# A change to a kernel

A Trainium2 kernel in raw Bass. Each change is traced through the code before it is run; then its result is given, and at the end why.

## The inputs

From the reference program:

~~~python
kernel_name = 'mk_gps_d1_gnn_r8_39b3cf'
~~~

The reference program's inputs, by name, type and shape:

~~~text
x: float32 [1250, 512]
src: int32 [20000]
dst: int32 [20000]
L0_gnn_W1: float32 [512, 512]
L0_gnn_b1: float32 [512]
L0_gnn_gamma: float32 [512]
L0_gnn_beta: float32 [512]
L0_gnn_W2: float32 [512, 512]
L0_gnn_b2: float32 [512]
L0_mix_Wq: float32 [512, 512]
L0_mix_bq: float32 [512]
L0_mix_Wk: float32 [512, 512]
L0_mix_bk: float32 [512]
L0_mix_Wv: float32 [512, 512]
L0_mix_bv: float32 [512]
L0_mix_Wo: float32 [512, 512]
L0_mix_bo: float32 [512]
L0_ffn_router_w: float32 [64, 512]
L0_ffn_w1: float32 [256, 512]
L0_ffn_b1: float32 [256]
L0_ffn_w2: float32 [512, 256]
L0_ffn_b2: float32 [512]
~~~

## The kernel

This version passes the check below. Parts that the changes do not touch are left out, as marked.

~~~python
from contextlib import ExitStack
import concourse.bass as bass
from concourse import mybir
F32 = mybir.dt.float32
F32R = mybir.dt.float32r
BF16 = mybir.dt.bfloat16
FP16 = mybir.dt.float16
I32 = mybir.dt.int32
U32 = mybir.dt.uint32
ALU = mybir.AluOpType
ACT = mybir.ActivationFunctionType
AX_X = mybir.AxisListType.X
P = 128
# ... lines 14 to 16 left out
        self.eng, self.sem, self.n = eng, sem, 0
# ... lines 18 to 21 left out
def gps_layer(nc, x, src, dst, W1, b1, gamma, beta, W2, b2, WqT, bq, WkT, bk, WvT, bv, WoT, bo,
              rwT, w1T, fb1, w2T, fb2, out):
    T, D = x.shape
    NB = -(-T // P)
    TP = NB * P
    LAST = T - (NB - 1) * P
    KC = D // P
    H = 8
    DH = D // H
    NPAIR = H // 2
    TILES = [(c, min(512, TP - c)) for c in range(0, TP, 512)]
    KTILES = [(c, min(512, T - c)) for c in range(0, T, 512)]
    NT = len(TILES)
    E = src.shape[0]
    EP = max(p for p in range(1, P + 1) if E % p == 0)
    EC = E // EP
    SC = 4 * P
    NSC = -(-E // SC) + NB
    NSC += NSC % 2
    NCH = 4 * NSC
    NE = rwT.shape[1]
# ... lines 43 to 45 left out
    NG = H * NB
# ... lines 47 to 51 left out
    with ExitStack() as ctx:
        def sb(name, shape, dt):
            return ctx.enter_context(nc.sbuf_tensor(name, shape, dt))
        def sem(name):
            return ctx.enter_context(nc.semaphore(name))
        ident = sb("ident", [P, P], F32)
        ones_m = sb("ones_m", [P, P], F32)
        mask_a = sb("mask_a", [P, P], F32)
        mask_b = sb("mask_b", [P, P], F32)
        head_ones = sb("head_ones", [P, P], F32)
        before = sb("before", [P, P], F32)
        iota_f = sb("iota_f", [P, P], F32)
# ... lines 64 to 69 left out
        rowsum = sb("rowsum", [P, NG], F32)
        negr = sb("negr", [P, NG], F32)
        negmax = sb("negmax", [P, 2], F32)
        dinv = sb("dinv", [P, NB], F32)
# ... lines 74 to 82 left out
        bkt_row = sb("bkt_row", [1, NSC], I32)
# ... lines 84 to 87 left out
        def at(name, kib, shape, dt):
            return nc.alloc_sbuf_tensor_at(name, shape, dt, offset=arena_base + int(kib * KIB))
# ... lines 90 to 94 left out
        X = at("X", 128, [P, NB, D], F32)
        QF = [at(f"qf{r}", 128 + 15 * r, [P, TP], F32) for r in range(2)]
# ... lines 97 to 103 left out
        e_dst = at("e_dst", 168.75, [EP, EC], I32)
        e_bkt = at("e_bkt", 169.5, [EP, EC], I32)
        e_bf = at("e_bf", 170.25, [EP, EC], F32)
        e_mask = at("e_mask", 171, [EP, EC], F32)
        e_cum = at("e_cum", 171.75, [EP, EC], F32)
        e_pos = at("e_pos", 172.5, [EP, EC], F32)
        e_tmp = at("e_tmp", 173.25, [EP, EC], I32)
        e_tot = at("e_tot", 174, [P, NB], F32)
        e_base = at("e_base", 174.125, [P, NB], F32)
        e_cnt = at("e_cnt", 174.25, [P, NB], F32)
        e_cnti = at("e_cnti", 174.375, [P, NB], I32)
        e_end = at("e_end", 174.5, [P, NB], F32)
        e_nsc = at("e_nsc", 174.625, [P, NB], F32)
        e_acc = at("e_acc", 174.75, [1, NSC], F32)
        e_fill = at("e_fill", 175, [P, NCH * 2 // 4], I32)
        QS = [at(f"qs{r}", 0 + 20 * r, [P, 2, TP], F32R) for r in range(2)]
        KS = [at(f"ks{r}", 10 + 20 * r, [P, TP], F32R) for r in range(2)]
        VS = [at(f"vs{r}", 15 + 20 * r, [P, NB, P], F32R) for r in range(2)]
        PT = [[at(f"pt{r}{'hl'[k]}", 40 + 20 * r + 10 * k, [P, NB, 2 * P], F32R) for k in range(2)] for r in range(2)]
        SN = [at(f"sn{r}", 80 + 5 * r, [P, T], F32) for r in range(2)]
# ... lines 124 to 147 stand in the diff
        W2_RAW = at("w2_raw", 42, [P, KC, D], F32)
        b2_all = at("b2_all", 50, [P, D], F32)
        ht = at("ht", 52, [P, 2, D], F32)
        H2 = [at("h2_hi", 60, [P, NB, D], F32R), at("h2_lo", 80, [P, NB, D], F32R)]
        row_junk = at("row_junk", 95, [P, TP], F32)
        XN = [at(f"xn{r}", kib, [P, D], F32) for r, kib in enumerate((36, 38, 3, 5))]
        X2T = [at("x2t_hi", 177, [P, KC, TP], F32R), at("x2t_lo", 40, [P, KC, TP], F32R)]
# ... lines 155 to 158 left out
        F2_RAW = at("f2_raw", 15, [P, FC, D], F32)
        F2 = [at("f2_hi", 19, [P, FC, D], F32R), at("f2_lo", 23, [P, FC, D], F32R)]
        fb2_all = at("fb2_all", 27, [P, D], F32)
        LG = at("LG", 100, [P, NB, NE], F32)
        EL = at("EL", 102.5, [P, NB, NE], F32)
# ... lines 164 to 166 left out
        zsum = at("zsum", 34.125, [P, NB], F32)
        l1neg = at("l1neg", 34.25, [P, NB], F32)
# ... lines 169 to 171 left out
        PS = ctx.enter_context(nc.psum_tensor("PS", [P, 8, 512], F32))
        ps_flat = PS[:, :, :].rearrange("p a b -> p (a b)")
        const_done = sem("const_done")
        x_pad = sem("x_pad")
        x_in = [sem(f"x_in{b}") for b in range(NB)]
        bias_in = sem("bias_in")
        edge_in = sem("edge_in")
# ... lines 179 to 187 left out
        etot_ready = sem("etot_ready")
        epre_ready = sem("epre_ready")
        scat_ready = sem("scat_ready")
        scat_done = sem("scat_done")
        edges_back = sem("edges_back")
# ... lines 193 to 202 left out
        h1_done = sem("h1_done")
# ... lines 204 to 207 left out
        ks_ps = sem("ks_ps")
        ks_read = sem("ks_read")
        qk_out = [sem("qk_out0"), sem("qk_out1")]
# ... lines 211 to 213 left out
        p_exp = sem("p_exp")
        p_pad = sem("p_pad")
        pt_ps = sem("pt_ps")
        pt_hi = sem("pt_hi")
        pt_lo = sem("pt_lo")
# ... lines 219 to 225 stand in the diff
        on_hi = sem("on_hi")
        on_lo = sem("on_lo")
        wo_in = sem("wo_in")
        wo_hi = sem("wo_hi")
        wo_lo = sem("wo_lo")
        xr_in = sem("xr_in")
        xr_b = sem("xr_b")
        wo_ps = sem("wo_ps")
        acc_done = sem("acc_done")
        e_ready = sem("e_ready")
# ... lines 236 to 239 left out
        ct_add = sem("ct_add")
# ... lines 241 to 243 left out
        dd_ready = sem("dd_ready")
        dr_ps = sem("dr_ps")
        dr_done = sem("dr_done")
# ... lines 247 to 271 left out
        el_done = sem("el_done")
# ... lines 273 to 283 left out
        def blk(b):
            return slice(b * P, (b + 1) * P)
# ... lines 286 to 288 left out
        def row_bcast(v):
            return v.rearrange("(a n) -> a n", a=1).to_broadcast([P, v.shape[0]])
        def w_view(w):
            return w.rearrange("(c p) n -> p c n", p=P)
        @block.sync
        def _(sp):
# ... lines 295 to 314 left out
            def load_head(h, slot):
# ... lines 316 to 321 left out
                sp.dma_start(VS[slot][:, :, :].bitcast(F32).rearrange("p b d -> p (b d)"),
                             v_dram[:, bass.ds(h, 1), :].rearrange("p a n -> p (a n)")).then_inc(stack_in[slot], 16)
            sp.wait_ge(v_lo, NB)
            sp.dma_start(v_dram, VV[:, :, :, :].bitcast(F32).rearrange("p h b d -> p h (b d)")).then_inc(v_out, 16)
            for j in range(2 * NPAIR):
                sp.wait_ge(qk_lo, NT * (j + 1))
                pr, d = j % NPAIR, (q_dram if j < NPAIR else k_dram)
                sp.dma_start(d[0, blk(pr), :], QH[j % 2][:, :].bitcast(F32)).then_inc(qk_out[j % 2], 16)
                sp.dma_start(d[1, blk(pr), :], QL[j % 2][:, :].bitcast(F32)).then_inc(qk_out[j % 2], 16)
                if j == NPAIR + 1:
                    sp.wait_ge(v_out, 16)
                    sp.wait_ge(qk_out[0], 32 * (NPAIR // 2 + 1))
                    load_head(0, 0)
                    load_head(1, 1)
            sp.wait_ge(qk_out[0], 32 * NPAIR)
            sp.wait_ge(qk_out[1], 32 * NPAIR)
            with sp.Fori(1, NPAIR) as p:
                for s in range(2):
# ... lines 340 to 351 stand in the diff
            sp.wait_ge(acc_done, NB)
            sp.dma_start(W2_RAW[:, :, :], w_view(W2)).then_inc(w2_in, 16)
            sp.dma_start(b2_all[:, :], row_bcast(b2)).then_inc(w2_in, 16)
            sp.wait_ge(h2_ps, NB)
            sp.dma_start(RW_RAW[:, :, :], w_view(rwT)).then_inc(f_in, 16)
            sp.dma_start(F1_RAW[:, :, :], w_view(w1T)).then_inc(f_in, 16)
            sp.dma_start(F2_RAW[:, :, :], w_view(w2T)).then_inc(f_in, 16)
            sp.dma_start(fb2_all[:, :], row_bcast(fb2)).then_inc(f_in, 16)
            for b in range(NB):
                n = P if b < NB - 1 else LAST
                sp.wait_ge(y_done, b + 1)
                sp.dma_start(out[b * P:b * P + n, :], ACC[0:n, b, :]).then_inc(out_done, 16)
            sp.wait_ge(out_done, 16 * NB)
        @block.gpsimd
        def _(gp):
            link = Chain(gp, pool)
            nc.gpsimd.memset(X[:, NB - 1, :], 0.0).then_inc(x_pad, 1)
# ... lines 369 to 377 left out
            link(nc.gpsimd.memset(head_ones[DH:P, DH:P], 1.0))
            nc.gpsimd.memset(ident[:, :], 0.0)
            link(nc.gpsimd.memset(before[:, :], 1.0))
            nc.gpsimd.affine_select(out=ident[:, :], in_=ident[:, :], compare_op=ALU.not_equal, fill=1.0,
                                    base=0, pattern=[[-1, P]], channel_multiplier=1)
            nc.gpsimd.affine_select(out=before[:, :], in_=before[:, :], compare_op=ALU.is_gt, fill=0.0,
                                    base=0, pattern=[[1, P]], channel_multiplier=-1)
            nc.gpsimd.iota(iota_f[:, :], pattern=[[1, P]], base=0, channel_multiplier=0,
                           allow_small_or_imprecise_dtypes=True)
            nc.gpsimd.iota(iota_h[:, :], pattern=[[1, TP]], base=0, channel_multiplier=0,
                           allow_small_or_imprecise_dtypes=True).then_inc(const_done, 1)
            gp.wait_ge(fill_out, 64)
            gp.wait_ge(scat_ready, 1)
            for c in range(EC):
# ... lines 392 to 413 stand in the diff
        def _(act):
            def xt_high(b):
                act.wait_ge(xt_ps, b + 1)
                nc.scalar.activation(XT[0][:, :, bass.ds(b * P, P)],
                                     PS[:, bass.ds(b % 2, 1), :].rearrange("p a (c t) -> p (a c) t", c=KC),
                                     ACT.Copy).then_inc(xt_hi, 1)
            def v_high(b):
                act.wait_ge(v_biased, b + 1)
                nc.scalar.activation(VV[:, :, bass.ds(b, 1), 0:DH].rearrange("p h a d -> p (h a) d"),
                                     vt[:, bass.ds(b % 2, 1), :].rearrange("p a (h d) -> p (a h) d", h=H),
                                     ACT.Copy).then_inc(v_hi, 1)
            xt_high(0)
            xt_high(1)
            for n in range(2):
                act.wait_ge(w_in[n], 16)
                nc.scalar.activation(WH[n][0][:, :, :], WRAW[n][:, :, :], ACT.Copy).then_inc(w_hi, 1)
# ... lines 430 to 434 left out
            for n in range(2):
                act.wait_ge(w_in[n + 2], 16)
                act.wait_ge((v_ps, h1_ps)[n], NB)
                nc.scalar.activation(WH[n][0][:, :, :], WRAW[n][:, :, :], ACT.Copy).then_inc(w_hi, 1)
# ... lines 439 to 441 left out
            for j in range(2 * NPAIR):
                pr = j % NPAIR
                bias = (bq_sb if j < NPAIR else bk_sb)[:, pr:pr + 1]
# ... lines 445 to 448 left out
                for t, (c0, w) in enumerate(TILES):
# ... lines 450 to 452 left out
                    nc.scalar.activation(QH[j % 2][:, c0:c0 + w], PS[:, n % 4, 0:w], ACT.Relu,
                                         bias=bias).then_inc(qk_act, 1)
            def exp_step(p, i):
# ... lines 456 to 459 left out
                nc.scalar.activation(PR[i % 2][:, 0:T], SN[i % 2][:, :], ACT.Exp, scale=-1.0,
                                     bias=negmax[:, i % 2:i % 2 + 1],
                                     accum_out=rowsum[:, bass.ds(g, 1)]).then_inc(p_exp, 1)
# ... lines 463 to 470 left out
            def out_step(p, k):
# ... lines 472 to 476 left out
                nc.scalar.activation(one(OM[keep, bass.ds(p, 1), cols]), PS[move, 6 + k % 2, 0:2 * P],
                                     ACT.Copy).then_inc(o_out, 1)
# ... lines 479 to 493 left out
            for r in range(2):
                act.wait_ge(qk_out[r], 32 * NPAIR)
            att_steps(0)
            with act.Fori(1, NPAIR) as p:
                att_steps(p)
            hi_step(NPAIR - 1, 2 * NB - 1)
            for k in range(NB - 2, NB):
# ... lines 501 to 509 stand in the diff
            def one_hot(i, par, wait=True):
                nc.scalar.activation(oh_dist[par][:, :], iota_h[:, :], ACT.Abs, scale=-1.0,
                                     bias=e_sf[:, bass.ds(i * 4 + 3, 1)]).then_inc(oh_dist_done, 1)
                act.wait_ge(oh_dist_done, i + 1)
                if wait:
                    act.wait_ge(ct_ps, i - 1)
# ... lines 516 to 521 stand in the diff
                one_hot(k * 2, 0)
                one_hot(k * 2 + 1, 1)
            act.wait_ge(ct_add, NB + NSC)
            for b in range(NB // 2):
                if b > 0:
                    act.wait_ge(deg_half, b)
                nc.scalar.activation(row_junk[:, :], CT[:, b, :], ACT.Copy, accum_out=deg[:, b:b + 1]).then_inc(deg_half, 1)
            act.wait_ge(deg_half, NB // 2)
            for b in range(NB):
                if b == NB // 2:
                    act.wait_ge(deg_dve, 1)
# ... lines 533 to 545 stand in the diff
                scale, bias = small[:, c:c + 1], small[:, KC + c:KC + c + 1]
                nc.scalar.activation(GR[0][:, c, :], G[:, c, :], ACT.Relu, scale=scale, bias=bias)
                nc.scalar.activation(G[:, c, :], G[:, c, :], ACT.Relu, scale=scale, bias=bias).then_inc(gr_relu, 1)
            act.wait_ge(g_ps, KC * NT)
            with act.Fori(0, NB) as b:
                act.wait_ge(h2_b, b + 1)
                nc.scalar.activation(one(H2[0][:, bass.ds(b, 1), :]), one(ht[:, bass.ds(b % 2, 1), :]), ACT.Copy,
                                     scale=dinv[:, bass.ds(b, 1)]).then_inc(h2_hi, 1)
            act.wait_ge(f_in, 64)
            for raw, hi in ((RW_RAW, RW[0]), (F1_RAW, F1[0]), (F2_RAW, F2[0])):
                nc.scalar.activation(hi[:, :, :], raw[:, :, :], ACT.Copy).then_inc(f_hi, 1)
            def x2t_high(b):
                act.wait_ge(x2t_ps, b + 1)
                nc.scalar.activation(X2T[0][:, :, blk(b)], PS[:, 2 + b % 2, :].rearrange("p (c t) -> p c t", c=KC),
                                     ACT.Copy).then_inc(x2t_hi, 1)
            def gelu(t, f):
                n, (c0, w) = FC * t + f, TILES[t]
                act.wait_ge(u_ps, n + 1)
                nc.scalar.activation(HF[:, f, c0:c0 + w], PS[:, (6, 7, 0)[n % 3], 0:w], ACT.Gelu,
                                     bias=fb1_sb[:, f:f + 1]).then_inc(u_gelu, 1)
                act.wait_ge(u_gelu, n + 1)
                nc.scalar.activation(HFH[0][:, f, c0:c0 + w], HF[:, f, c0:c0 + w], ACT.Copy).then_inc(u_hi, 1)
            for b in range(8):
                x2t_high(b)
            act.wait_ge(a2_ps, NB)
            gelu(0, 0)
            gelu(0, 1)
            x2t_high(8)
            x2t_high(9)
            for t in (1, 2):
# ... lines 576 to 584 stand in the diff
            link = Chain(ve, dve)
            def rsqrt(out_t, in_t, n):
                t, ti = nt_a[:, 0:n], nt_i[:, 0:n]
                link(V.tensor_scalar(ti, in_t.bitcast(I32), 1, None, ALU.logical_shift_right))
                link(V.tensor_scalar(out_t.bitcast(I32), ti, float(-0x5F3759DF), -1.0, ALU.add, ALU.mult))
                for _ in range(3):
                    link(V.scalar_tensor_tensor(t, out_t, -0.5, out_t, ALU.mult, ALU.mult))
                    link(V.tensor_tensor(t, t, in_t, ALU.mult))
                    link(V.scalar_tensor_tensor(out_t, t, 1.5, out_t, ALU.add, ALU.mult))
            def layernorm(b0, b1, src_of, dst_of, free, arrived, done):
                for b in range(b0, b1):
                    arrived(b)
                    last = V.bn_stats(ln_st[:, b, :], src_of(b))
                link(last)
                for b in range(b0, b1):
                    last = V.bn_aggr(ln_mv[:, b, :], ln_st[:, b, :])
                link(last)
                link(V.tensor_scalar(var_c[:, b0:b1], ln_mv[:, b0:b1, 1], EPS_LN, None, ALU.add))
                rsqrt(rstd[:, b0:b1], var_c[:, b0:b1], b1 - b0)
                for b in range(b0, b1):
# ... lines 605 to 624 stand in the diff
                                ALU.subtract).then_inc(w_lo, 1)
            def xt_low(b):
                ve.wait_ge(xt_hi, b + 1)
                V.tensor_tensor(XT[1][:, :, bass.ds(b * P, P)],
                                PS[:, bass.ds(b % 2, 1), :].rearrange("p a (c t) -> p (a c) t", c=KC),
                                XT[0][:, :, bass.ds(b * P, P)].bitcast(F32), ALU.subtract).then_inc(xt_lo, 1)
            def v_bias(b):
                ve.wait_ge(v_ps, b + 1)
                V.tensor_tensor(one(vt[:, bass.ds(b % 2, 1), :]), one(PS[:, bass.ds(b % 2 + 2, 1), :]), bv_all[:, :],
                                ALU.add).then_inc(v_biased, 1)
            def h1_bias(b):
                ve.wait_ge(h1_ps, b + 1)
                V.tensor_tensor(one(H1[:, bass.ds(b, 1), :]), one(PS[:, bass.ds(b % 2 + 4, 1), :]), b1_all[:, :],
                                ALU.add).then_inc(h1_done, 1)
            def v_low(b):
                ve.wait_ge(v_hi, b + 1)
                V.tensor_tensor(VV[:, :, bass.ds(b, 1), DH:P].rearrange("p h a d -> p (h a) d"),
                                vt[:, bass.ds(b % 2, 1), :].rearrange("p a (h d) -> p (a h) d", h=H),
                                VV[:, :, bass.ds(b, 1), 0:DH].rearrange("p h a d -> p (h a) d").bitcast(F32),
                                ALU.subtract).then_inc(v_lo, 1)
            xt_low(0)
# ... lines 646 to 657 stand in the diff
                h1_bias(b)
                v_low(b)
                xt_low(b + 2)
            ve.wait_ge(v_lo, NB - 3)
            v_bias(NB - 2)
            h1_bias(NB - 2)
# ... lines 664 to 670 left out
            def edge_offsets():
                ve.wait_ge(epre_ready, 1)
# ... lines 673 to 688 left out
            def edge_places():
                link(V.tensor_copy(e_tmp[:, :], e_pos[:, :]))
                link(V.tensor_scalar(pos_i[:, :], e_tmp[:, :], 2, P - 1, ALU.logical_shift_right, ALU.bitwise_and))
                link(V.tensor_scalar(pos_i[:, :], pos_i[:, :], float(NCH), None, ALU.mult))
                link(V.tensor_scalar(e_bkt[:, :], e_tmp[:, :], 9, 2, ALU.logical_shift_right, ALU.logical_shift_left))
                link(V.tensor_tensor(pos_i[:, :], pos_i[:, :], e_bkt[:, :], ALU.add))
                link(V.tensor_scalar(e_tmp[:, :], e_tmp[:, :], 3, None, ALU.bitwise_and))
                link(V.tensor_tensor(pos_i[:, :], pos_i[:, :], e_tmp[:, :], ALU.add))
                link(V.tensor_scalar(pairs[:, :, 0], e_dst[:, :], P - 1, None, ALU.bitwise_and))
                V.tensor_copy(pairs[:, :, 1], e_src[:, :]).then_inc(scat_ready, 1)
            def superchunk_offsets():
                link(V.memset(e_acc[:, :], 0.0))
                for b in range(NB):
# ... lines 702 to 708 stand in the diff
                for t, (c0, w) in enumerate(TILES):
                    n, c = NT * j + t, slice(c0, c0 + w)
                    ve.wait_ge(qk_act, n + 1)
                    V.tensor_tensor(lo[:, c], f[:, c], hi[:, c].bitcast(F32), ALU.subtract).then_inc(qk_lo, 1)
                if j == 0:
                    edge_offsets()
# ... lines 715 to 721 left out
            ve.wait_ge(ks_ps, 1)
# ... lines 723 to 727 left out
            def neg_step(p, i):
# ... lines 729 to 732 left out
                V.tensor_scalar(SN[i % 2][:, :], ps_flat[:, 0:T], negr[:, bass.ds(g, 1)], None, ALU.mult, ALU.min,
                                accum_out=negmax[:, i % 2:i % 2 + 1]).then_inc(s_neg, 1)
            def lo_step(p, i):
                g = p * (2 * NB) + i
                q = slice((i % 2) * P, (i % 2 + 1) * P)
                for part, (b0, b1) in enumerate(PARTS):
                    ve.wait_ge(pt_hi, g * 2 + (part + 1))
                    V.tensor_tensor(PT[i // 2 % 2][1][:, b0:b1, q], pt_banks(b0, b1),
                                    PT[i // 2 % 2][0][:, b0:b1, q].bitcast(F32), ALU.subtract).then_inc(pt_lo, 1)
# ... lines 742 to 748 left out
            ve.wait_ge(ks_ps, 1)
            for s in range(2):
                V.memset(PR[s][:, T:TP], 0.0).then_inc(p_pad, 1)
            att_steps(0)
            with ve.Fori(1, NPAIR) as p:
                att_steps(p)
# ... lines 755 to 793 stand in the diff
                    ve.wait_ge(ct_ps, i - 1)
                for j in range(4):
                    col = bass.ds(i * 4 + j, 1)
                    if j < 3:
                        V.tensor_scalar(OHS[4 * par + j][:, :], iota_h[:, :], e_sf[:, col], None, ALU.is_equal)
                    V.tensor_scalar(OHD[4 * par + j][:, :], iota_h[:, 0:P], e_df[:, col], None,
                                    ALU.is_equal).then_inc(oh_dve, 1)
            def add_counts(i, par):
                off = ve.value_load(bkt_row[0:1, bass.ds(i, 1)], min_val=0, max_val=(NB - 1) * TP)
                ve.wait_ge(ct_ps, i + 1)
                ve.wait_ge(ct_add, i + NB)
                V.tensor_tensor(ct_flat[:, bass.ds(off, T)], ps_flat[:, par * 2048:par * 2048 + T],
                                ct_flat[:, bass.ds(off, T)], ALU.add).then_inc(ct_add, 1)
# ... lines 807 to 833 left out
            def channel_stats(c):
# ... lines 835 to 840 left out
                for t, (c0, w) in enumerate(KTILES):
                    last = V.bn_stats(ln_st[:, t, :], G[:, c, c0:c0 + w])
# ... lines 843 to 897 left out
            def hidden_low(t):
                c0, w = TILES[t]
# ... lines 900 to 925 left out
            for b in range(NB):
                last = V.max(top8[:, b, :], LG[:, b, :])
            link(last)
            for b in range(NB):
                last = V.max_index(idx8[:, b, :], top8[:, b, :], LG[:, b, :])
# ... lines 931 to 950 left out
            ve.wait_ge(el_done, NB)
# ... lines 952 to 955 left out
            for b in range(NB):
                V.scalar_tensor_tensor(ACC[:, b, :], fb2_all[:, :], gate[:, b:b + 1], ACC[:, b, :],
                                       ALU.mult, ALU.add).then_inc(y_b, 1)
            for b in range(NB):
                ve.wait_ge(y_ps, b + 1)
                ve.wait_ge(y_b, b + 1)
                V.scalar_tensor_tensor(ACC[:, b, :], PS[:, 1 + b % 3, :], gate[:, b:b + 1], ACC[:, b, :],
                                       ALU.mult, ALU.add).then_inc(y_done, 1)
        @block.tensor
        def _(pe):
            MM = nc.tensor.matmul
            def product(out_t, pairs_t):
                steps = [(a[i], b[j]) for a, b in pairs_t for i, j in ((0, 0), (0, 1), (1, 0))]
                for s, (l, r) in enumerate(steps):
# ... lines 970 to 978 stand in the diff
                    pe.wait_ge(xt_lo, b - 1)
                for c in range(KC):
                    last = nc.tensor.transpose(PS[:, b % 2, c * P:(c + 1) * P], X[:, b, c * P:(c + 1) * P], ident[:, :])
                last.then_inc(xt_ps, 1)
            transpose_x(0)
            transpose_x(1)
            for b in range(NB):
                pe.wait_ge(xt_lo, b + 1)
                for n, (ready, used) in enumerate(((v_ps, v_biased), (h1_ps, h1_done))):
                    if b == 0:
                        pe.wait_ge(w_lo, n + 1)
                    if b >= 2:
                        pe.wait_ge(used, b - 1)
                    product(PS[:, 2 + 2 * n + b % 2, :], [([XT[l][:, c, blk(b)] for l in range(2)],
                                                           [WH[n][l][:, c, :] for l in range(2)])
# ... lines 994 to 999 stand in the diff
                for b in range(NB):
                    g = 2 * NB * (j - NPAIR) + b
                    last = MM(PS[:, 6, g:g + NB + 1:NB], QF[j % 2][:, blk(b)], head_ones[:, DH - 1:DH + 1],
                              start=True, stop=True)
                if j == 2 * NPAIR - 1:
                    last.then_inc(ks_ps, 1)
                else:
                    last.then_inc(ks_read, 1)
            for j in range(2 * NPAIR):
# ... lines 1009 to 1011 left out
                for t, (c0, w) in enumerate(TILES):
# ... lines 1013 to 1023 left out
            def scores(p, i):
# ... lines 1025 to 1029 left out
                for part in range(2):
                    for t, (c0, w) in enumerate(KTILES):
                        last = MM(PS[:, t, 0:w], QS[s][:, part, blk(i % NB)], KS[s][:, c0:c0 + w],
                                  start=part == 0, stop=part == 1)
                last.then_inc(s_ready, 1)
            def transposes(p, i):
                g = p * (2 * NB) + i
                pe.wait_ge(p_exp, g + 1)
                for part, (b0, b1) in enumerate(PARTS):
                    if not (first(p) and i == 0):
                        pe.wait_ge(pt_lo, g * 2 - (1 - part))
                    for b in range(b0, b1):
                        last = nc.tensor.transpose(PS[:, 3 + b // 4, b % 4 * P:(b % 4 + 1) * P], PR[i % 2][:, blk(b)],
                                                   ident[:, :])
                    last.then_inc(pt_ps, 1)
            def values(p, k, half):
                if half == 0:
                    pe.wait_ge(pt_lo, p * (4 * NB) + 4 * (k + 1))
                    if not (first(p) and k < 2):
                        pe.wait_ge(o_out, p * NB + k - 1)
                for b in range(half * NB // 2, (half + 1) * NB // 2):
                    for part in range(2):
                        last = MM(PS[:, 6 + k % 2, 0:2 * P], VS[k // (NB // 2)][:, b, :], PT[k % 2][part][:, b, :],
                                  start=b == 0 and part == 0, stop=b == NB - 1 and part == 1)
                if half == 1:
                    last.then_inc(av_done, 1)
# ... lines 1056 to 1066 left out
                        values(p - 1, k + NB, half)
            pe.wait_ge(p_pad, 2)
            att_steps(0)
            with pe.Fori(1, NPAIR) as p:
                att_steps(p)
            transposes(NPAIR - 1, 2 * NB - 1)
# ... lines 1073 to 1098 stand in the diff
                for j in range(4):
                    if j < 3:
                        pe.wait_ge(oh_dve, i * 4 + (j + 1))
                    else:
                        pe.wait_ge(oh_dve, i * 4 + 4)
                        pe.wait_ge(oh_act, i + 1)
                    for t, (c0, w) in enumerate(KTILES):
                        last = MM(PS[:, 4 * par + t, 0:w], OHD[4 * par + j][:, :], OHS[4 * par + j][:, c0:c0 + w],
# ... lines 1107 to 1122 stand in the diff
                    last = MM(PS[:, n % 8, 0:w], HS[l][:, b, c * P:(c + 1) * P], CTR[:, b, c0:c0 + w],
                              start=b == 0 and l == 0, stop=b == NB - 1 and l == 1)
                if b == NB - 1:
                    last.then_inc(g_ps, 1)
            for b in range(NB):
                pe.wait_ge(ct_ready, b + 1)
# ... lines 1129 to 1134 stand in the diff
                    pe.wait_ge(g_done, n - 7)
                for b in range(NB):
                    agg1(n, b)
            def h2_part(b, c):
                for k, (i, j) in enumerate(((0, 0), (0, 1), (1, 0))):
                    last = MM(PS[:, (b + 4) % 8, :], GR[i][:, c, blk(b)], W2H[j][:, c, :],
                              start=c == 0 and k == 0, stop=c == KC - 1 and k == 2)
                if c == KC - 1:
                    last.then_inc(h2_ps, 1)
            pe.wait_ge(w2_lo, 1)
            pe.wait_ge(g_done, KC * NT - 3)
# ... lines 1146 to 1149 left out
            pe.wait_ge(g_done, KC * NT)
# ... lines 1151 to 1156 left out
            def agg2(b):
# ... lines 1158 to 1161 left out
                for d in range(NB):
                    if b == 0:
                        pe.wait_ge(h2_lo, d + 1)
                    for l in range(2):
                        last = MM(PS[:, A2_BANKS[b % 4], :], CTR[:, d, blk(b)], H2[l][:, d, :],
                                  start=d == 0 and l == 0, stop=d == NB - 1 and l == 1)
                last.then_inc(a2_ps, 1)
            def transpose_x2(b):
# ... lines 1170 to 1172 left out
                for c in range(KC):
                    last = nc.tensor.transpose(PS[:, 2 + b % 2, c * P:(c + 1) * P], XN[b % 4][:, c * P:(c + 1) * P],
# ... lines 1175 to 1262 left out
~~~

## The check

Each version is built for the chip and then run in the instruction-level simulator with its race detector on. The run must end, and the outputs must be finite and agree with the reference within bounds. A version can fail by a data race, a semaphore race, a deadlock, NaN or inf, wrong values, a read of memory that it has not written, or a refusal by the build. The simulator fills memory that was never written with NaN and refuses most reads of bytes that still belong to an earlier tile. The race detector takes semaphore waits and drains, with what follows from them, as order. Queue order serves between TensorE's matmuls and transposes, except in the row-tile case below; on another engine it does not order a compute instruction's write after an earlier compute instruction's read, whatever the distance. It also counts as data races, when nothing orders them, two engines on one PSUM bank and 32-partition quadrant, reads included; two matmuls from different row tiles of one tiling mode into one bank and quadrant; and two Pool instructions in which different Q7 cores both read or both write the same 16 partitions, the cores being counted from each operand's start partition. A wait on an engine's compute instruction covers its earlier compute instructions. Most reads of SBUF or PSUM bytes last written under another tensor's name are refused, padding included.

## Change 1, to the kernel above

~~~diff
--- before.py
+++ after.py
@@ -124,24 +124,24 @@
         PR = [at(f"pr{r}", 90 + 5 * r, [P, TP], F32) for r in range(2)]
         OP = at("OP", 100, [P, NPAIR, TP], F32)
         OM = at("OM", 120, [P, NPAIR, TP], F32)
-        DG = [at(f"dg{r}", 80 + 5 * r, [P, NB, P], F32) for r in range(2)]
         ON = [at("on_hi", 40, [P, NPAIR, TP], F32R), at("on_lo", 60, [P, NPAIR, TP], F32R)]
         WO = [at("wo_hi", 0, [P, KC, D], F32R), at("wo_lo", 8, [P, KC, D], F32R)]
         WO_RAW = at("wo_raw", 140, [P, KC, D], F32)
-        XR = at("XR", 16, [P, NB, D], F32)
-        bo_all = at("bo_all", 36, [P, D], F32)
+        bo_all = at("bo_all", 148, [P, D], F32)
+        head_rows = at("head_rows", 155, [P, D], F32)
+        sums_t = at("sums_t", 80, [H, TP], F32)
         ACC = at("ACC", 157, [P, NB, D], F32)
         CT = at("CT", 105, [P, NB, TP], F32)
         CTR = at("CTR", 105, [P, NB, TP], F32R)
         OHS = [at(f"ohs{r}", 80 + 2.5 * r, [P, TP], BF16) for r in range(8)]
-        OHD = [at(f"ohd{r}", 100 + 0.25 * r, [P, P], BF16) for r in range(8)]
-        e_load = at("e_load", 102, [P, NCH, 2], I32)
-        e_df = at("e_df", 103.625, [P, NCH], F32)
+        OHD = [at(f"ohd{r}", 28 + 0.25 * r, [P, P], BF16) for r in range(8)]
+        e_load = at("e_load", 24, [P, NCH, 2], I32)
+        e_df = at("e_df", 26, [P, NCH], F32)
         oh_dist = [at(f"oh_dist{r}", 60 + 2.5 * r, [P, TP], BF16) for r in range(2)]
-        e_sf = at("e_sf", 36, [P, NCH], F32)
-        DGD = at("DGD", 16, [P, NB, P], F32)
+        e_sf = at("e_sf", 27, [P, NCH], F32)
         HS = [at("hs_hi", 60, [P, NB, D], F32R), at("hs_lo", 80, [P, NB, D], F32R)]
         G = at("G", 16, [P, KC, TP], F32)
+        roots_t = at("roots_t", 100, [1, TP], F32)
         dinv_all = at("dinv_all", 36, [P, TP], F32)
         GR = [at("gr_hi", 177, [P, KC, TP], F32R), at("gr_lo", 16, [P, KC, TP], F32R)]
         W2H = [at("w2_hi", 0, [P, KC, D], F32R), at("w2_lo", 8, [P, KC, D], F32R)]
@@ -219,7 +219,10 @@
         av_done = sem("av_done")
         o_out = sem("o_out")
         rinv_done = sem("rinv_done")
-        diag_done = sem("diag_done")
+        edges_placed = sem("edges_placed")
+        rt_ps = sem("rt_ps")
+        head_rows_done = sem("head_rows_done")
+        rt_done = sem("rt_done")
         o_sum = sem("o_sum")
         r_ps = sem("r_ps")
         on_f = sem("on_f")
@@ -340,12 +343,6 @@
                     sp.wait_ge(av_done, (p - 1) * NB + (s + 1) * (NB // 2))
                     load_head(p * 2 + s, s)
             sp.wait_ge(av_done, NG // 2)
-            sp.dma_start(WO_RAW[:, :, :], w_view(WoT)).then_inc(wo_in, 16)
-            sp.wait_ge(x_pad, 2)
-            sp.dma_start(XR[:, 0:NB - 1, :], x[0:(NB - 1) * P, :].rearrange("(b p) d -> p b d", p=P)).then_inc(xr_in, 16)
-            sp.dma_start(XR[0:LAST, NB - 1, :], x[(NB - 1) * P:T, :]).then_inc(xr_in, 16)
-            sp.dma_start(bo_all[:, :], row_bcast(bo)).then_inc(xr_in, 16)
-            sp.wait_ge(on_lo, NPAIR * NT)
             sp.wait_ge(scat_done, 16 * EC)
             sp.dma_start(e_load[:, :, :].rearrange("p c t -> p (c t)"),
                          e_dram.rearrange("(p c) t -> p (c t)", p=P)).then_inc(edges_back, 16)
@@ -392,22 +389,37 @@
                 nc.gpsimd.indirect_dma_start(
                     out=e_dram, out_offset=bass.IndirectOffsetOnAxis(ap=pos_i[:, c:c + 1], axis=0),
                     in_=pairs[:, c, :], in_offset=None).then_inc(scat_done, 16)
-            gp.wait_ge(av_done, NG // 2)
-            nc.gpsimd.memset(XR[:, NB - 1, :], 0.0).then_inc(x_pad, 1)
-            gp.wait_ge(rinv_done, 1)
-            for p in range(NPAIR):
-                gp.wait_ge(r_ps, p * NT)
-                for s in range(2):
-                    nc.gpsimd.tensor_tensor(
-                        DG[s][:, :, :], ident[:, None, :].to_broadcast([P, NB, P]),
-                        rowsum[:, p * (2 * NB) + s * NB:p * (2 * NB) + (s + 1) * NB].rearrange("p (a b) -> p a b", b=1).to_broadcast([P, NB, P]),
-                        ALU.mult).then_inc(diag_done, 1)
+            gp.wait_ge(edges_placed, 1)
+            gp.wait_ge(h1_done, NB)
+            gp.wait_ge(ks_ps, 1)
+            gp.wait_ge(qk_out[0], 32 * NPAIR)
+            gp.wait_ge(qk_out[1], 32 * NPAIR)
+            nc.gpsimd.memset(ACC[:, NB - 1, :], 0.0).then_inc(x_pad, 1)
+            gp.wait_ge(x_pad, 2)
+            gp.dma_start(ACC[:, 0:NB - 1, :], x[0:(NB - 1) * P, :].rearrange("(b p) d -> p b d", p=P)).then_inc(xr_in, 16)
+            gp.dma_start(ACC[0:LAST, NB - 1, :], x[(NB - 1) * P:T, :]).then_inc(xr_in, 16)
+            gp.dma_start(bo_all[:, :], row_bcast(bo)).then_inc(xr_in, 16)
+            gp.dma_start(WO_RAW[:, :, :], w_view(WoT)).then_inc(wo_in, 16)
+            link(nc.gpsimd.memset(head_rows[:, :], 1.0))
+            link(nc.gpsimd.affine_select(out=head_rows[:, :], in_=head_rows[:, :], compare_op=ALU.is_ge, fill=0.0,
+                                         base=0, pattern=[[1, D]], channel_multiplier=-DH))
+            nc.gpsimd.affine_select(out=head_rows[:, :], in_=head_rows[:, :], compare_op=ALU.is_ge, fill=0.0,
+                                    base=DH - 1, pattern=[[-1, D]], channel_multiplier=DH).then_inc(head_rows_done, 1)
             gp.wait_ge(xr_in, 48)
-            nc.gpsimd.tensor_tensor(XR[:, :, :], XR[:, :, :], bo_all[:, None, :].to_broadcast([P, NB, D]),
+            nc.gpsimd.tensor_tensor(ACC[:, :, :], ACC[:, :, :], bo_all[:, None, :].to_broadcast([P, NB, D]),
                                     ALU.add).then_inc(xr_b, 1)
-            gp.wait_ge(dd_ready, 1)
-            nc.gpsimd.tensor_tensor(DGD[:, :, :], ident[:, None, :].to_broadcast([P, NB, P]),
-                                    dinv[:, :, None].to_broadcast([P, NB, P]), ALU.mult).then_inc(diag_done, 1)
+            for p in range(NPAIR - 1):
+                gp.wait_ge(o_out, NB * (p + 1))
+                nc.gpsimd.tensor_tensor(OP[:, p, :], OP[:, p, :], OM[:, p, :], ALU.add).then_inc(o_sum, 1)
+            gp.wait_ge(wo_lo, 1)
+            gp.wait_ge(xr_b, 1)
+            nc.gpsimd.memset(CT[:, 7:NB, :], 0.0)
+            gp.wait_ge(o_sum, NPAIR)
+            nc.gpsimd.memset(CT[:, 3:7, :], 0.0)
+            gp.wait_ge(on_lo, NPAIR * NT)
+            link(nc.gpsimd.memset(CT[:, 0:3, :], 0.0))
+            for b in range(NB):
+                nc.gpsimd.tensor_copy(CT[:, b, b * P:(b + 1) * P], ident[:, :]).then_inc(ct_add, 1)
         def one(ap3):
             return ap3.rearrange("p a d -> p (a d)")
         @block.scalar
@@ -501,9 +513,12 @@
                 out_step(NPAIR - 1, k)
             act.wait_ge(wo_in, 16)
             nc.scalar.activation(WO[0][:, :, :], WO_RAW[:, :, :], ACT.Copy).then_inc(wo_hi, 1)
-            for p in range(NPAIR):
-                for t, (c0, w) in enumerate(TILES):
-                    act.wait_ge(on_f, NT * p + t + 1)
+            act.wait_ge(rt_ps, 1)
+            nc.scalar.activation(sums_t[:, :], ps_flat[0:H, 3 * 512:3 * 512 + TP], ACT.Copy).then_inc(rt_done, 1)
+            act.wait_ge(av_done, NG // 2)
+            for t, (c0, w) in enumerate(TILES):
+                for p in range(NPAIR):
+                    act.wait_ge(on_f, NPAIR * t + p + 1)
                     nc.scalar.activation(ON[0][:, p, c0:c0 + w], OP[:, p, c0:c0 + w], ACT.Copy).then_inc(on_hi, 1)
             act.wait_ge(w2_in, 32)
             nc.scalar.activation(W2H[0][:, :, :], W2_RAW[:, :, :], ACT.Copy).then_inc(w2_hi, 1)
@@ -516,6 +531,7 @@
                 nc.scalar.activation(OHS[4 * par + 3][:, :], oh_dist[par][:, :], ACT.Relu, scale=-1.0,
                                      bias=ones_m[:, 0:1]).then_inc(oh_act, 1)
             act.wait_ge(e_ready, 1)
+            act.wait_ge(wo_ps, NB)
             one_hot(0, 0, wait=False)
             one_hot(1, 1, wait=False)
             with act.Fori(1, NSC // 2) as k:
@@ -533,13 +549,16 @@
                 nc.scalar.activation(CTR[:, b, :], CT[:, b, :], ACT.Copy).then_inc(ct_ready, 1)
                 if b == 1:
                     act.wait_ge(dd_ready, 1)
+                    act.wait_ge(rt_ps, 2)
+                    nc.scalar.activation(roots_t[:, :], ps_flat[0:1, 5 * 512:5 * 512 + TP], ACT.Copy).then_inc(rt_done, 1)
                 if b >= 1:
                     nc.scalar.activation(HS[0][:, b - 1, :], H1[:, b - 1, :], ACT.Copy,
                                          scale=dinv[:, b - 1:b]).then_inc(hs_hi, 1)
+                if 3 <= b < 3 + NT:
+                    c0, w = TILES[b - 3]
+                    act.wait_ge(dr_ps, b - 2)
+                    nc.scalar.activation(dinv_all[:, c0:c0 + w], PS[:, 6 + (b - 3) % 2, 0:w], ACT.Copy).then_inc(dr_done, 1)
             nc.scalar.activation(HS[0][:, NB - 1, :], H1[:, NB - 1, :], ACT.Copy, scale=dinv[:, NB - 1:NB]).then_inc(hs_hi, 1)
-            for t, (c0, w) in enumerate(TILES):
-                act.wait_ge(dr_ps, t + 1)
-                nc.scalar.activation(dinv_all[:, c0:c0 + w], PS[:, 6 + t % 2, 0:w], ACT.Copy).then_inc(dr_done, 1)
             act.wait_ge(hs_lo, NB)
             for c in range(KC):
                 act.wait_ge(bn_done, max(c, 1))
@@ -576,9 +595,9 @@
                 for f in range(FC):
                     gelu(t, f)
             act.wait_ge(top_done, 1)
-            with act.Fori(0, NB) as b:
-                nc.scalar.activation(one(EL[:, bass.ds(b, 1), :]), one(LG[:, bass.ds(b, 1), :]), ACT.Exp,
-                                     bias=l1neg[:, bass.ds(b, 1)], accum_out=zsum[:, bass.ds(b, 1)]).then_inc(el_done, 1)
+            for b in range(NB):
+                nc.scalar.activation(EL[:, b, :], LG[:, b, :], ACT.Exp, bias=l1neg[:, b:b + 1],
+                                     accum_out=zsum[:, b:b + 1]).then_inc(el_done, 1)
         @block.vector
         def _(ve):
             V = nc.vector
@@ -605,20 +624,11 @@
                     free(b)
                     V.tensor_scalar(dst_of(b), src_of(b), ln_mv[:, b, 0:1], rstd[:, b:b + 1],
                                     ALU.subtract, ALU.mult).then_inc(done, 1)
-            ve.wait_ge(edge_in, 32)
-            ve.wait_ge(const_done, 1)
-            link(V.tensor_scalar(e_bkt[:, :], e_dst[:, :], 7, None, ALU.logical_shift_right))
-            link(V.tensor_copy(e_bf[:, :], e_bkt[:, :]))
-            def bucket_total(b):
-                V.tensor_scalar(e_mask[:, :], e_bf[:, :], iota_f[0:EP, bass.ds(b, 1)], None, ALU.is_equal, ALU.add,
-                                accum_out=e_tot[0:EP, bass.ds(b, 1)]).then_inc(etot_ready, 1)
-            bucket_total(0)
-            with ve.Fori(1, NB) as b:
-                ve.wait_ge(etot_ready, b)
-                bucket_total(b)
-            for b0, b1 in ((0, 2), (2, 6), (6, NB)):
+            def layernorm_1(b0, b1):
                 layernorm(b0, b1, lambda b: X[:, b, :], lambda b: X[:, b, :], lambda b: None,
                           lambda b: ve.wait_ge(x_in[b], 16), xn_ready)
+            layernorm_1(0, 2)
+            layernorm_1(2, 6)
             def weight_low(n):
                 ve.wait_ge(w_hi, n + 1)
                 V.tensor_tensor(WH[n % 2][1][:, :, :], WRAW[n % 2][:, :, :], WH[n % 2][0][:, :, :].bitcast(F32),
@@ -646,12 +656,24 @@
             xt_low(1)
             weight_low(0)
             weight_low(1)
+            layernorm_1(6, NB)
+            ve.wait_ge(edge_in, 32)
+            ve.wait_ge(const_done, 1)
+            link(V.tensor_scalar(e_bkt[:, :], e_dst[:, :], 7, None, ALU.logical_shift_right))
+            link(V.tensor_copy(e_bf[:, :], e_bkt[:, :]))
+            def bucket_total(b):
+                V.tensor_scalar(e_mask[:, :], e_bf[:, :], iota_f[0:EP, b:b + 1], None, ALU.is_equal, ALU.add,
+                                accum_out=e_tot[0:EP, b:b + 1]).then_inc(etot_ready, 1)
             ve.wait_ge(bias_in, 16 * 7)
             for b in range(2):
                 v_bias(b)
                 h1_bias(b)
                 v_low(b)
                 xt_low(b + 2)
+                for e in range(b * NB // 2, (b + 1) * NB // 2):
+                    if e > 0:
+                        ve.wait_ge(etot_ready, e)
+                    bucket_total(e)
             with ve.Fori(2, NB - 2) as b:
                 ve.wait_ge(v_lo, b - 1)
                 v_bias(b)
@@ -702,7 +724,8 @@
                     link(V.scalar_tensor_tensor(e_acc[:, :], iota_f[0:1, 0:NSC], e_end[0:1, b:b + 1], e_acc[:, :],
                                                 ALU.is_ge, ALU.add))
                 link(V.tensor_scalar(e_acc[:, :], e_acc[:, :], float(NB - 1), float(TP), ALU.min, ALU.mult))
-                link(V.tensor_copy(bkt_row[:, :], e_acc[:, :]))
+                V.tensor_copy(bkt_row[:, :], e_acc[:, :]).then_inc(edges_placed, 1)
+                ve.wait_ge(edges_placed, 1)
             EDGE_J = (NB + 1) // 2
             for j in range(2 * NPAIR):
                 f, hi, lo = QF[j % 2], QH[j % 2], QL[j % 2]
@@ -755,39 +778,38 @@
             lo_step(NPAIR - 1, 2 * NB - 1)
             ve.wait_ge(p_exp, NG)
             V.reciprocal(rowsum[:, :], rowsum[:, :]).then_inc(rinv_done, 1)
-            ve.wait_ge(wo_hi, 1)
-            V.tensor_tensor(WO[1][:, :, :], WO_RAW[:, :, :], WO[0][:, :, :].bitcast(F32), ALU.subtract).then_inc(wo_lo, 1)
             ve.wait_ge(o_out, NG // 2)
-            for p in range(NPAIR):
-                V.tensor_tensor(OP[:, p, :], OP[:, p, :], OM[:, p, :], ALU.add).then_inc(o_sum, 1)
-            for p in range(NPAIR):
-                for t, (c0, w) in enumerate(TILES):
-                    n, c = NT * p + t, slice(c0, c0 + w)
-                    ve.wait_ge(r_ps, n + 1)
-                    ve.wait_ge(o_sum, p + 1)
-                    V.tensor_tensor(OP[:, p, c], PS[:, n % 4, 0:w], OP[:, p, c], ALU.mult).then_inc(on_f, 1)
-                    if n > 0:
-                        pp, (cc, ww) = (n - 1) // NT, TILES[(n - 1) % NT]
-                        ve.wait_ge(on_hi, n)
-                        V.tensor_tensor(ON[1][:, pp, cc:cc + ww], OP[:, pp, cc:cc + ww],
-                                        ON[0][:, pp, cc:cc + ww].bitcast(F32), ALU.subtract).then_inc(on_lo, 1)
-            cc, ww = TILES[-1]
-            ve.wait_ge(on_hi, NPAIR * NT)
-            V.tensor_tensor(ON[1][:, NPAIR - 1, cc:cc + ww], OP[:, NPAIR - 1, cc:cc + ww],
-                            ON[0][:, NPAIR - 1, cc:cc + ww].bitcast(F32), ALU.subtract).then_inc(on_lo, 1)
+            V.tensor_tensor(OP[:, NPAIR - 1, :], OP[:, NPAIR - 1, :], OM[:, NPAIR - 1, :], ALU.add).then_inc(o_sum, 1)
+            ve.wait_ge(o_sum, NPAIR)
+            def normalise(t, p):
+                n, (c0, w) = NPAIR * t + p, TILES[t]
+                ve.wait_ge(r_ps, n + 1)
+                V.tensor_tensor(OP[:, p, c0:c0 + w], PS[:, n % 3, 0:w], OP[:, p, c0:c0 + w], ALU.mult).then_inc(on_f, 1)
+            def normal_low(t, p):
+                n, (c0, w) = NPAIR * t + p, TILES[t]
+                ve.wait_ge(on_hi, n + 1)
+                V.tensor_tensor(ON[1][:, p, c0:c0 + w], OP[:, p, c0:c0 + w], ON[0][:, p, c0:c0 + w].bitcast(F32),
+                                ALU.subtract).then_inc(on_lo, 1)
+            steps = [(t, p) for t in range(NT) for p in range(NPAIR)]
+            for n, (t, p) in enumerate(steps):
+                normalise(t, p)
+                if n == 1:
+                    ve.wait_ge(wo_hi, 1)
+                    V.tensor_tensor(WO[1][:, :, :], WO_RAW[:, :, :], WO[0][:, :, :].bitcast(F32),
+                                    ALU.subtract).then_inc(wo_lo, 1)
+                if n > 0:
+                    normal_low(*steps[n - 1])
+            normal_low(*steps[-1])
+            ve.wait_ge(edges_back, 16)
+            V.tensor_copy(e_df[:, :], e_load[:, :, 0])
+            V.tensor_copy(e_sf[:, :], e_load[:, :, 1]).then_inc(e_ready, 1)
+            ve.wait_ge(e_ready, 1)
             ve.wait_ge(xr_b, 1)
             with ve.Fori(0, NB) as b:
                 ve.wait_ge(wo_ps, b + 1)
                 V.tensor_tensor(one(ACC[:, bass.ds(b, 1), :]), one(PS[:, bass.ds(b % 4 + 4, 1), :]),
-                                one(XR[:, bass.ds(b, 1), :]), ALU.add).then_inc(acc_done, 1)
-            ve.wait_ge(on_lo, NPAIR * NT)
-            link(V.memset(CT[:, :, :], 0.0))
-            for b in range(NB):
-                V.tensor_copy(CT[:, b, b * P:(b + 1) * P], ident[:, :]).then_inc(ct_add, 1)
-            ve.wait_ge(edges_back, 16)
-            V.tensor_copy(e_df[:, :], e_load[:, :, 0])
-            V.tensor_copy(e_sf[:, :], e_load[:, :, 1]).then_inc(e_ready, 1)
-            ve.wait_ge(e_ready, 1)
+                                one(ACC[:, bass.ds(b, 1), :]), ALU.add).then_inc(acc_done, 1)
+            ve.wait_ge(ct_add, NB)
             ct_flat = CT[:, :, :].rearrange("p b t -> p (b t)")
             def one_hots(i, par, wait=True):
                 if wait:
@@ -970,9 +992,6 @@
                     last = MM(out_t, l, r, start=s == 0, stop=s == len(steps) - 1)
                 return last
             pe.wait_ge(const_done, 1)
-            pe.wait_ge(etot_ready, NB)
-            MM(PS[:, 7, 0:NB], before[0:EP, :], e_tot[0:EP, :], start=True, stop=True)
-            MM(PS[:, 7, 64:64 + NB], ones_m[0:EP, :], e_tot[0:EP, :], start=True, stop=True).then_inc(epre_ready, 1)
             def transpose_x(b):
                 pe.wait_ge(xn_ready, b + 1)
                 if b >= 2:
@@ -994,6 +1013,10 @@
                                                           for c in range(KC)]).then_inc(ready, 1)
                 if b + 2 < NB:
                     transpose_x(b + 2)
+                if b == NB - 3:
+                    pe.wait_ge(etot_ready, NB)
+                    MM(PS[:, 7, 0:NB], before[0:EP, :], e_tot[0:EP, :], start=True, stop=True)
+                    MM(PS[:, 7, 64:64 + NB], ones_m[0:EP, :], e_tot[0:EP, :], start=True, stop=True).then_inc(epre_ready, 1)
             pe.wait_ge(v_biased, NB)
             def key_sums(j):
                 pe.wait_ge(qk_act, NT * (j + 1))
@@ -1073,26 +1096,35 @@
             values(NPAIR - 1, NB - 2, 1)
             values(NPAIR - 1, NB - 1, 0)
             values(NPAIR - 1, NB - 1, 1)
-            for p in range(NPAIR):
-                pe.wait_ge(diag_done, 2 * (p + 1))
-                for t, (c0, w) in enumerate(TILES):
-                    n, tb = NT * p + t, slice(c0 // P, (c0 + w) // P)
-                    if n >= 4:
-                        pe.wait_ge(on_f, n - 3)
-                    else:
-                        pe.wait_ge(pt_lo, 2 * NG)
-                    for s, mask in enumerate((mask_a, mask_b)):
-                        last = MM(PS[:, n % 4, 0:w], mask[:, :], DG[s][:, tb, :].rearrange("p b t -> p (b t)"),
-                                  start=s == 0, stop=s == 1)
-                    last.then_inc(r_ps, 1)
+            pe.wait_ge(pt_lo, 2 * NG)
+            pe.wait_ge(rinv_done, 1)
+            for b in range(NB):
+                last = nc.tensor.transpose(ps_flat[0:H, 3 * 512 + b * P:3 * 512 + (b + 1) * P], rowsum[:, b:NG:NB], ident[:, :])
+            last.then_inc(rt_ps, 1)
+            def spread_sums(t):
+                c0, w = TILES[t]
+                for p in range(NPAIR):
+                    n = NPAIR * t + p
+                    if n >= 3:
+                        pe.wait_ge(on_f, n - 2)
+                    MM(PS[:, n % 3, 0:w], head_rows[0:H, blk(p)], sums_t[:, c0:c0 + w], start=True, stop=True).then_inc(r_ps, 1)
+            def project(t):
+                pe.wait_ge(on_lo, NPAIR * (t + 1))
+                for b in range(TILES[t][0] // P, (TILES[t][0] + TILES[t][1]) // P):
+                    if b >= 4:
+                        pe.wait_ge(acc_done, b - 3)
+                    product(PS[:, 4 + b % 4, :], [([ON[l][:, c, blk(b)] for l in range(2)],
+                                                   [WO[l][:, c, :] for l in range(2)]) for c in range(KC)]).then_inc(wo_ps, 1)
+            pe.wait_ge(rt_done, 1)
+            pe.wait_ge(head_rows_done, 1)
+            spread_sums(0)
+            spread_sums(1)
             pe.wait_ge(wo_lo, 1)
-            pe.wait_ge(on_lo, NPAIR * NT)
             pe.wait_ge(o_out, NG // 2)
-            for b in range(NB):
-                if b >= 4:
-                    pe.wait_ge(acc_done, b - 3)
-                product(PS[:, 4 + b % 4, :], [([ON[l][:, c, blk(b)] for l in range(2)], [WO[l][:, c, :] for l in range(2)])
-                                              for c in range(KC)]).then_inc(wo_ps, 1)
+            project(0)
+            spread_sums(2)
+            project(1)
+            project(2)
             def counts(i, par, wait=True):
                 if wait:
                     pe.wait_ge(ct_add, i + NB - 1)
@@ -1107,16 +1139,19 @@
                                   start=j == 0, stop=j == 3)
                 last.then_inc(ct_ps, 1)
             pe.wait_ge(acc_done, NB)
+            pe.wait_ge(on_f, NPAIR * NT)
             with pe.Fori(0, NSC // 2) as k:
                 counts(k * 2, 0)
                 counts(k * 2 + 1, 1)
             pe.wait_ge(ct_add, NB + NSC)
-            pe.wait_ge(diag_done, 2 * NPAIR + 1)
-            for t, (c0, w) in enumerate(TILES):
-                if t >= 2:
-                    pe.wait_ge(dr_done, t - 1)
-                MM(PS[:, 6 + t % 2, 0:w], ones_m[:, :], DGD[:, c0 // P:(c0 + w) // P, :].rearrange("p b t -> p (b t)"),
-                   start=True, stop=True).then_inc(dr_ps, 1)
+            pe.wait_ge(dd_ready, 1)
+            for b in range(NB):
+                last = nc.tensor.transpose(ps_flat[0:1, 5 * 512 + b * P:5 * 512 + (b + 1) * P], dinv[:, b:b + 1], ident[:, :])
+            last.then_inc(rt_ps, 1)
+            pe.wait_ge(rt_done, 2)
+            def spread_roots(t):
+                c0, w = TILES[t]
+                MM(PS[:, 6 + t % 2, 0:w], ones_m[0:1, :], roots_t[:, c0:c0 + w], start=True, stop=True).then_inc(dr_ps, 1)
             def agg1(n, b):
                 c, (c0, w) = n // NT, TILES[n % NT]
                 for l in range(2):
@@ -1129,6 +1164,12 @@
                 pe.wait_ge(hs_lo, b + 1)
                 for n in range(2 * NT):
                     agg1(n, b)
+                if b == 1:
+                    spread_roots(0)
+                    spread_roots(1)
+                if b == 3:
+                    pe.wait_ge(dr_done, 1)
+                    spread_roots(2)
             pe.wait_ge(dr_done, NT)
             for n in range(2 * NT, KC * NT):
                 if n >= 8:
~~~

### Trace

1. Hunks in order.
 - Allocations: DG, XR and DGD go. bo_all moves to 148, head_rows is at 155, sums_t at 80, roots_t at 100, OHD at 28, e_load at 24, e_df at 26, e_sf at 27.
 - Semaphores: diag_done goes; edges_placed, rt_ps, head_rows_done, rt_done arrive.
 - sync: WO, x and bo loads leave, as does the `on_lo` wait before the e_load DMA.
 - gpsimd: fills ACC with x plus bo during attention, builds head_rows, adds OP and OM for pairs 0 to 2, clears CT and writes its diagonal.
 - scalar: copies sums_t and roots_t, copies OP to ON[0] tile by tile, copies dinv_all inside the CTR loop, waits `wo_ps`, unrolls EL.
 - vector: the last layernorm group and bucket totals move later; edges_placed; new normalise order; ACC added in place.
 - tensor: etot matmuls move to b == NB-3; transposes replace diagonal products; projection interleaves with spread_sums; spread_roots sits inside aggregation.

2. Sizes. `x2t_high(8)`, `x2t_high(9)` and W2_RAW spanning 42 to 50 give NB=10, D=512, KC=4, NPAIR=4, TP=1280, NT=3, NG=80. The old e_load slot of 1.625 KiB bounds NCH at 208, so e_load ends by 25.625, e_df by 26.82, e_sf by 27.82, and OHD fills 28 to 30. CT is 105 to 155, head_rows 155 to 157, ACC 157 to 177. These touch but do not overlap.

3. Early vector work. Can PE at b=7 starve on `etot_ready`? Vector runs e=0..4 after b=0 and e=5..9 after b=1, each but e=0 with `ve.wait_ge(etot_ready, e)`, so ten increments arrive without needing PE past the first blocks. PE trips use banks 0,1 and 2 to 5, so bank 7 is free for the etot products. Layernorm blocks 6..9 are produced before vector's b=0 step, and PE's `transpose_x(6)` merely waits for xn_ready. No cycle.

4. ACC written early. Could its bytes still be in use? It covers e_dst through e_fill. Pool waits fill_out 64, edges_placed, and both qk_out at 128 (4 values of j per parity, 32 each). The stores at j=6 and 7 follow qk_lo, which covers all earlier vector work, including edge work in that loop. sync waited v_out at j=5 before issuing j=6. `ks_ps` covers PE reads of QF. pos_i and pairs are in left-out lines; the earlier ACC write by vector had no scat_done wait either, so their place is not shown to be disturbed. Row 9 is memset, x_pad reaches 2, then the DMAs land, and xr_in 48 is waited before the add. Every ACC byte is written under its name.

5. WO_RAW at 140 to 148 and bo_all at 148 to 150 follow the same qk_out waits. They lie beyond OM, which ends at 140. The CT[7:10] memset covers 140 to 155 and waits wo_lo (vector read, itself after the scalar read via wo_hi) and xr_b. Closed.

6. head_rows. The first select keeps j-64p >= 0, the second keeps 63-j+64p >= 0, so row p has ones in columns 64p..64p+63. With `head_rows[0:H, blk(p)]`, output partition m gets head 2p + m//64. `rowsum[:, b:NG:NB]` takes columns b, b+10, ..., b+70, one per head since g = h*10+b. Transposes give [8,128] in banks 3,4,5 with no slice crossing a bank. The values are right. The pool memset and selects are linked.

7. Banks there. PE waits pt_lo 160 and rinv_done before writing banks 3 to 5. Scalar copies them to sums_t, PE waits rt_done 1. sums_t reuses SN[0]: scalar's own exp reads are ordered through p_exp, rinv_done and rt_ps. PE's K=8 products start at partition 0, so no second row tile appears.

8. The normalise pipeline. spread n uses bank n%3 and waits on_f n-2: n=3 waits 1, n=7 waits 5, n=11 waits 9, each exactly the previous reader. Does project(0) lock? It needs on_lo 4 and wo_lo; vector reaches normal_low of step 3 after normalise(4), for which r_ps 5 already exists. normalise(8) needs r_ps 9, issued after project(0), which has no acc_done wait. project(1) waits acc_done 1; vector needs r_ps 12 first, and spread_sums(2) precedes project(1). The edges_back wait depends only on av_done and scat_done. Free of cycles. Banks 4 to 7 for project are released by rt_done and o_out 40.

9. OP sums on pool. o_out reaches 10(p+1) when pair p's ten out_steps are complete; scalar then writes only other pairs. The first lines of out_step are left out, but its increment follows the printed OM write. Vector adds pair 3 after o_out 40. Both sides wait o_sum 4, the total, so mixed incrementers cannot satisfy it early.

10. CT. Rows 3..6 are OM bytes, cleared after o_sum 4; rows 0..2 are OP[1..3], cleared after on_lo 12, which follows the scalar reads through on_hi. The linked last memset covers the two before it. ct_add takes ten pool increments, then vector's start only after `ve.wait_ge(ct_add, NB)`. PE's waits i+9 are 9, 10, 11, and the eleventh can only be add_counts(0). No ambiguous increment.

11. Reuse by one-hots. e_load and OHD overlay QS[1]; sync waits av_done 40, vector follows o_out. OHS overlays sums_t and oh_dist overlays ON low; vector has passed wo_ps 10 in its ACC loop, and scalar has the added `act.wait_ge(wo_ps, NB)`. PE waits on_f 12 before counts writes banks 0 to 2.

12. roots. Transposes of `dinv[:, b:b+1]` fill banks 5,6,7 (2560+1280=3840 columns, inside 4096) after all counts were read. Scalar at b=1 waits dd_ready and rt_ps 2; PE waits rt_done 2, so bank 5 is clear for agg n=5. spread_roots(0,1) needs hs_lo 2, supplied by HS at b=1 and 2, before scalar blocks at b=3 on dr_ps 1. spread_roots(2) comes after hs_lo 4, from b=4, and dr_done 1; scalar needs it at b=5. agg uses banks 0 to 5 meanwhile; banks 6,7 wait for dr_done 3. dinv_all at 36 to 41 overlays ON only at 40, already read.

13. Forecast. The Trainium skill's PSUM page requires engines to be kept apart by bank and quadrant; each new handover carries a semaphore. The riskiest new access is the early ACC fill over edge buffers, closed by `gp.wait_ge(edges_placed, 1)` and the two `qk_out` waits. Remaining doubt is in left-out placements. The forecast is that the version passes.

Verdict before the run: it passes the check (chance of passing: 81 in 100).

### Result

The version passed the check.

## Why change 1 passed

A near version failed with a data race:

~~~text
RaceCondition: Single-core race (core 0)
WRITE(CT_111) without proper synchronization with prior op READ(head_rows_108) which is PE instruction #2705, but this WRITE is only synchronized with PE instructions through #2702.
Prior Instruction I-6024 :  PE Matmult wait:S[on_f]>=2 out=[dt.float32@PS_set+512:[[4096, 128], [1, 512]]] in=[dt.float32@sums_t_109_set+512:[[1280, 8], [1, 512]], dt.float32@head_rows_108_set:[[512, 8], [1, 128]]] start_tensor_calc=True stop_tensor_calc=True tile_size=(32, 128) tile_position=(0, 0)  update:S[r_ps]++1
Current Instruction I-874 :  PL Memset wait:S[xr_b]>=1 out=[dt.float32@CT_111_set+8960:[[12800, 128], [1, 3840]]] mode=Const constant=0 
~~~

From that version to this one:

~~~diff
--- before.py
+++ after.py
@@ -129,5 +129,5 @@
         WO_RAW = at("wo_raw", 140, [P, KC, D], F32)
         bo_all = at("bo_all", 148, [P, D], F32)
-        head_rows = at("head_rows", 150, [P, D], F32)
+        head_rows = at("head_rows", 155, [P, D], F32)
         sums_t = at("sums_t", 80, [H, TP], F32)
         ACC = at("ACC", 157, [P, NB, D], F32)
~~~

The easiest break is pool's early clear of `CT[:, 7:NB, :]`. The byte map keeps it right. `CT` starts at 105 KiB and its rows are 5 KiB, so rows 7 to 9 cover 140 to 155. `head_rows = at("head_rows", 155, [P, D], F32)` begins exactly there and ends at 157, where `ACC` starts.

The clear's waits do not cover the later readers of `head_rows`. `wo_lo` comes from vector after `normalise` n=1, which waited `r_ps` 2, so it covers the spread products n=0 and n=1 only. `xr_b` is pool's own increment. PE reads `head_rows` through n=11.

In the near version `head_rows` lay at 150 to 152, inside the cleared range. The message names that pair. The memset at element offset 8960 is row 7. The matmult waits `on_f` 2 and writes bank 1 from `sums_t` column 512, which is n=4. Being ordered only through #2702, with #2705 as n=4, fits n=1 as the last covered product. The rule, from the message, is that a write to bytes with another engine's unordered earlier read is a race. The two versions differ only in the offset, so the clear keeps its early start and no longer shares bytes with that operand.

The pass settles nothing about the chip.

The trace in hindsight. The forecast was right. Step 2 decided it: `head_rows` at 155 to 157 only touches `CT`, which ends at 155. Step 5 gives the cleared range, 140 to 155, and the waits on the other bytes there. 

Step 13 ranks the `ACC` fill as riskiest, while the near run shows the tighter place was the `head_rows` boundary. Step 4 on the edge buffers and the `o_out` part of step 9 rested partly on left-out lines. The pass settles both for the simulator.

To carry over. When a clear is moved earlier and a new operand is placed beside it, compute both byte ranges to the last KiB, and find which reader iterations the clear's waits really cover: here `wo_lo` covered two of twelve.
